# A change to a kernel

A Trainium2 kernel in raw Bass. Each change is traced through the code before it is run; then its result is given, and at the end why.

## The inputs

From the reference program:

~~~python
kernel_name = 'mk_decoder_preln_d1_seqx_r4_666b13'
~~~

The reference program's inputs, by name, type and shape:

~~~text
x: float32 [8, 512, 256]
ctx_1024: float32 [8, 512, 256]
mask_BxS2_bk0: bool [8, 512]
L0_attn_head_dim_mask: int32 [128]
L0_attn_w_q: float32 [256, 128]
L0_attn_w_k: float32 [256, 128]
L0_attn_w_v: float32 [256, 128]
L0_attn_w_o: float32 [128, 256]
L0_xattn_W: float32 [256, 256]
L0_xattn_b: float32 [256]
L0_ffn_w_gate: float32 [1024, 256]
L0_ffn_w_up: float32 [1024, 256]
L0_ffn_w_down: float32 [256, 1024]
~~~

## The kernel

This version passes the check below. Parts that the changes do not touch are left out, as marked.

~~~python
import itertools
import math
from contextlib import ExitStack
import concourse.bass as bass
from concourse import mybir
F32 = mybir.dt.float32
F32R = mybir.dt.float32r
BF16 = mybir.dt.bfloat16
F16 = mybir.dt.float16
I32 = mybir.dt.int32
ALU = mybir.AluOpType
ACT = mybir.ActivationFunctionType
AX = mybir.AxisListType
P = 128
EPS = 1e-5
AMAX_MIN = 1e-5
Q_MAX = 127.0
MASKED = -3.0e38
V_NORM = 16.0
F16_TOP = 2.0 ** 15
P_TOP = math.log(2.0 ** 12)
NORM_TOP = 2.0 ** -30
NORM_MIN = 1.0e-24
X_SCALE = 2.0 ** 11
PROJ_SCALE = 2.0 ** -15
ROUND = 1.5 * 2 ** 23
F16_BASE = 1536.0
F16_BITS = 0x6600
ROUND_F16 = ROUND + F16_BITS
STEP = 2.0 ** -24
A_FRONT = """Q/0 K/0 V/0 S0/0 S1/0 VT/0 YP0/0 S2/0 S3/0 P0/0 YP1/0 P1/0 SS/0 Q/1 P2/0 K/1 P3/0 V/1 H/0 YP0/1 VT/1
    S0/1 S1/1 Y0/0 S2/1 YP1/1 SS/1 Y1/0"""
A_NEXT = "S3/1 Q/2 K/2 H/1 Y0/1 Y1/1"
A_STEPS = "SS Q K YP0 V VT S0 S1 S2 YP1 S3 H Y0 Y1"
FRONT_BANKS = ["a0", "a1", "g", "e", "b0"]
FRONT_TURN = ["u", "d", "a0", "a1", "e", "g", "u", "d", "a0", "a1", "g"]
SECOND_BANKS = ["d", "a0", "b0", "u", "g", "d"]
NEXT_BANKS = ["a0", "a1"]
E_BANK = "e"
FIRST_SUM_BANK = "b0"
def a_heir(step, n):
    return "V" if n > 0 and step == "VT" else None
def a_tables():
    def keys(entries):
        return [(entry.split("/")[0], int(entry.split("/")[1])) for entry in entries]
    front, following = keys(A_FRONT.split()), keys(A_NEXT.split())
    later = [(step, n) for n in range(2, 8) for step in A_STEPS.split()]
    later = [key for key in later if key not in following]
    turns = [itertools.chain(FRONT_BANKS, itertools.cycle(FRONT_TURN)), iter(SECOND_BANKS), itertools.cycle(NEXT_BANKS)]
    place, banks, before, last = {}, {}, {}, {}
    for part, turn in zip((front, following, later), turns):
        for step, n in part:
            if a_heir(step, n):
                banks[step, n] = banks[a_heir(step, n), n]
            else:
                if step[:2] not in ("YP", "SS"):
                    place[step, n] = len(place)
                if step == "SS":
                    banks[step, n] = FIRST_SUM_BANK if n < 2 else E_BANK
                else:
                    banks[step, n] = E_BANK if part is later and step[:2] == "YP" else next(turn)
                before[step, n] = last.get(banks[step, n])
            last[banks[step, n]] = step, n
    return place, banks, before, last
# ... lines 65 to 70 stand in the diff
ACT_WHOLE = [("Q", 0), ("VT", 0), ("P0", 0), ("P2", 0)] + [("H", n) for n in range(8)]
DVE_WHOLE = [("K", 0), ("P1", 0), ("P3", 0)]
B_LO = ["XT0", "XT1"]
NBL = len(B_LO)
X_SLOTS = 4
AP_SLOTS = 4
YP_SLOTS = 2
C_SLOTS = 3
LAST = 7
POOL_O = [(7, t) for t in range(4)]
DVE_O = [(n, t) for n in range(8) for t in range(4) if (n, t) not in POOL_O]
POOL_DN = [(6, t) for t in range(4)] + [(7, t) for t in range(3)]
DVE_DN = [(n, t) for n in range(8) for t in range(4) if (n, t) not in POOL_DN]
DVE_SUMS = [2, 3, 4, 5]
ACT_SUMS = [m for m in range(6) if m not in DVE_SUMS]
SILU = [(6, j) for j in range(4, 8)] + [(7, j) for j in range(8)]
PE_ORDER = """
    W.sumQ/0 W.sumK/0 W.sumV/0 A.Q/0 A.K/0 A.V/0 W.r/0 A.S0/0 A.S1/0 W.ws/0 A.VT/0 A.S2/0 E.SS/0 A.S3/0 E.SS/1
    A.P0/0 E.YP0/0 A.P1/0 W.vs/0 E.YP1/0 A.Q/1 A.P2/0 A.K/1 A.P3/0 A.V/1 A.H/0 E.YP0/1 A.S0/1 A.S1/1 A.Y0/0 E.YP1/1
    A.S2/1 F.total/0 A.Y1/0 A.S3/1 A.Q/2 A.K/2 E.SS/2 B.XT0/0 B.XT1/0 A.H/1 B.XP0/0 B.XP1/0 A.Y0/1 A.Y1/1 B.S0/0
    B.S1/0 B.S2/0 B.S3/0 E.YP0/2 A.V/2 A.S0/2 B.O0/0 A.S1/2 A.S2/2 B.O1/0 A.S3/2 B.O2/0 B.O3/0 B.XT0/1 B.XT1/1
    E.YP1/2 B.XP0/1 B.XP1/1 A.H/2 B.S0/1 B.S1/1 A.Y0/2 C.u0/0 C.g0/0 B.S2/1 A.Y1/2 C.g1/0 E.SS/3 B.S3/1 A.Q/3 C.u1/0
    C.g2/0 A.K/3 C.u2/0 A.V/3 C.g3/0 B.O0/1 A.S0/3 C.g4/0 A.S1/3 B.O1/1 C.u3/0 C.g5/0 B.O2/1 B.O3/1 C.u4/0 A.S2/3
    B.XT0/2 B.XT1/2 A.S3/3 C.g6/0 E.YP0/3 C.u5/0 B.XP0/2 B.XP1/2 C.DN0/0 E.YP1/3 C.u6/0 C.g7/0 B.S0/2 C.u7/0 C.DN1/0
    C.g0/1 B.S1/2 B.S2/2 C.g1/1 C.u0/1 B.S3/2 E.SS/4 C.u1/1 A.H/3 C.g2/1 C.DN2/0 A.Y0/3 C.u2/1 C.DN3/0 C.g3/1 A.Y1/3
    C.u3/1 B.O0/2 C.g4/1 B.O1/2 C.u4/1 A.Q/4 C.g5/1 B.O2/2 C.u5/1 A.K/4 B.O3/2 A.V/4 B.XT0/3 C.g6/1 B.XT1/3 E.YP0/4
    C.u6/1 C.DN0/1 C.g7/1 A.S0/4 B.XP0/3 C.u7/1 B.XP1/3 E.YP1/4 C.DN1/1 A.S1/4 A.S2/4 C.g0/2 B.S0/3 A.S3/4 C.g1/2
    C.u0/2 C.DN2/1 B.S1/3 C.g2/2 B.S2/3 C.u1/2 B.S3/3 C.u2/2 C.g3/2 C.DN3/1 E.SS/5 A.H/4 C.u3/2 B.O0/3 A.Y0/4 A.Y1/4
    C.g4/2 C.u4/2 B.O1/3 C.g5/2 A.Q/5 A.K/5 C.g6/2 B.O2/3 C.u5/2 B.O3/3 B.XT0/4 C.u6/2 C.g7/2 B.XT1/4 C.DN0/2
    E.YP0/5 B.XP0/4 B.XP1/4 C.u7/2 A.V/5 C.DN1/2 B.S0/4 B.S1/4 C.g0/3 A.S0/5 B.S2/4 C.u0/3 A.S1/5 C.g1/3 A.S2/5
    C.u1/3 C.DN2/2 A.S3/5 C.g2/3 C.DN3/2 C.u2/3 B.S3/4 C.g3/3 B.O0/4 C.u3/3 E.YP1/5 C.g4/3 C.u4/3 B.O1/4 C.g5/3
    E.SS/6 A.H/5 C.g6/3 C.u5/3 C.DN0/3 A.Y0/5 A.Y1/5 B.O2/4 C.g7/3 A.Q/6 A.K/6 B.O3/4 A.V/6 A.S0/6 C.g0/4 B.XT0/5
    B.XT1/5 C.u6/3 C.DN1/3 A.S1/6 C.u7/3 A.S2/6 B.XP0/5 B.XP1/5 C.u0/4 C.g1/4 A.S3/6 E.YP0/6 C.DN2/3 B.S0/5 B.S1/5
    C.u1/4 C.DN3/3 C.g2/4 B.S2/5 C.u2/4 C.g3/4 B.S3/5 C.u3/4 A.H/6 E.YP1/6 A.Y0/6 A.Y1/6 C.g4/4 E.SS/7 A.Q/7 B.O0/5
    A.K/7 C.g5/4 B.O1/5 C.u4/4 C.g6/4 B.O2/5 B.O3/5 C.g7/4 B.XT0/6 B.XT1/6 C.u5/4 A.V/7 A.S0/7 B.XP0/6 B.XP1/6
    A.S1/7 A.S2/7 C.DN0/4 C.u6/4 C.g0/5 A.S3/7 B.S0/6 C.u7/4 B.S1/6 C.g1/5 B.S2/6 E.YP0/7 C.g2/5 C.u0/5 B.S3/6
    C.u1/5 C.g3/5 A.H/7 C.u2/5 C.DN1/4 C.u3/5 A.Y0/7 A.Y1/7 C.g4/5 C.u4/5 B.O0/6 C.DN2/4 B.O1/6 B.O2/6 C.g5/5 B.O3/6
    B.XT0/7 C.u5/5 B.XT1/7 C.g6/5 E.YP1/7 B.XP0/7 B.XP1/7 C.DN3/4 C.g7/5 C.u6/5 C.DN0/5 B.S0/7 B.S1/7 C.u7/5 B.S2/7
    B.S3/7 C.g0/6 C.u0/6 C.g1/6 C.DN1/5 C.u1/6 C.g2/6 B.O0/7 C.u2/6 C.g3/6 C.DN2/5 C.g4/6 C.u3/6 B.O1/7 B.O2/7
    C.g5/6 C.u4/6 C.g6/6 C.u5/6 C.DN3/5 B.O3/7 C.xT0/7 C.u6/6 C.g7/6 C.g0/7 C.u7/6 C.DN0/6 C.u0/7 C.xT1/7 C.g1/7
    C.u1/7 C.g2/7 C.DN1/6 C.g3/7 C.u2/7 C.u3/7 C.xT2/7 C.g4/7 C.u4/7 C.xT3/7 C.u5/7 C.g5/7 C.DN2/6 C.g6/7 C.hT0/7
    C.u6/7 C.g7/7 C.u7/7 C.DN3/6 C.hT1/7 C.DN0/7 C.hT2/7 C.DN1/7 C.hT3/7 C.DN2/7 C.DN3/7""".split()
ACT_ORDER = """
    A.xT0/1 W.qkv/0 A.xT1/1 A.Q/0 W.sq/0 W.r/0 E.sq/0 E.sq/1 A.VT/0 A.exp0/0 A.exp1/0 A.P0/0 W.hi/0 W.va/0 A.exp2/0
    E.YP0/0 E.hi/1 E.YP1/0 A.exp3/0 A.Q/1 A.P2/0 A.K/1 A.xT0/2 F.sum0/0 A.xT1/2 A.VT/1 F.sum1/0 A.H/0 W.wo/0 E.YP0/1
    E.hi/0 A.exp0/1 A.P0/1 E.YP1/1 A.exp1/1 A.P1/1 A.exp2/1 A.P2/1 A.exp3/1 A.P3/1 E.sq/2 A.K/2 B.norm0/0 B.norm1/0
    A.Q/2 B.XT0/0 E.hi/2 B.XT1/0 F.sign0/0 A.H/1 B.XP0/0 B.XP1/0 F.sign1/0 B.mask/0 B.exp0/0 B.P0/0 B.exp1/0 B.P1/0
    B.exp2/0 B.P2/0 F.sign2/0 B.exp3/0 B.mask/1 E.YP0/2 B.P3/0 A.VT/2 B.norm0/1 A.exp0/2 A.xT0/3 A.P0/2 A.exp1/2
    A.P1/2 B.norm1/1 A.exp2/2 A.P2/2 A.exp3/2 A.P3/2 B.XT0/1 B.XT1/1 C.norm0/0 F.sign3/0 A.xT1/3 B.XP0/1 B.XP1/1
    F.sign4/0 C.norm1/0 F.sign5/0 A.H/2 E.sq/3 B.exp0/1 B.P0/1 C.t0/0 E.YP1/2 B.exp1/1 C.t1/0 B.P1/1 B.exp2/1 B.P2/1
    A.Q/3 B.exp3/1 C.t2/0 B.P3/1 B.mask/2 A.K/3 E.hi/3 C.t3/0 A.VT/3 B.norm0/2 C.t4/0 A.xT0/4 A.xT1/4 C.t5/0
    A.exp0/3 A.exp1/3 A.P0/3 B.norm1/2 A.P1/3 C.hb1/0 B.XT0/2 B.XT1/2 C.norm0/1 E.YP0/3 C.t6/0 B.XP0/2 B.XP1/2
    C.norm1/1 A.exp2/3 C.t7/0 A.P2/3 A.exp3/3 A.P3/3 B.exp0/2 C.t0/1 E.sq/4 B.P0/2 E.YP1/3 C.t1/1 C.hb3/0 B.exp1/2
    B.P1/2 B.exp2/2 B.P2/2 A.H/3 C.t2/1 B.exp3/2 B.P3/2 C.t3/1 E.hi/4 B.mask/3 C.t4/1 A.Q/4 C.t5/1 B.norm0/3 C.hb1/1
    B.norm1/3 A.xT0/5 A.K/4 B.XT0/3 C.t6/1 B.XT1/3 A.xT1/5 C.norm0/2 E.YP0/4 C.norm1/2 C.t7/1 B.XP0/3 A.VT/4 B.XP1/3
    A.exp0/4 A.P0/4 C.hb3/1 C.t0/2 A.exp1/4 A.P1/4 A.exp2/4 C.t1/2 A.P2/4 A.exp3/4 A.P3/4 B.exp0/3 C.t2/2 B.P0/3
    E.YP1/4 E.sq/5 B.exp1/3 B.P1/3 C.t3/2 B.exp2/3 B.P2/3 B.mask/4 A.H/4 B.exp3/3 B.P3/3 E.hi/5 C.t4/2 C.hb1/2
    C.t5/2 C.t6/2 B.norm0/4 B.norm1/4 C.norm0/3 B.XT0/4 A.K/5 A.Q/5 B.XT1/4 C.t7/2 E.YP0/5 B.XP0/4 B.XP1/4 C.norm1/3
    A.xT0/6 E.sq/6 C.hb3/2 A.xT1/6 A.VT/5 B.exp0/4 C.t0/3 B.P0/4 B.exp1/4 B.P1/4 A.exp0/5 C.t1/3 A.P0/5 A.exp1/5
    A.exp2/5 A.P1/5 C.t2/3 A.P2/5 A.exp3/5 A.P3/5 C.t3/3 B.exp2/4 B.exp3/4 B.P2/4 C.t4/3 E.YP1/5 C.t5/3 B.P3/4
    C.norm0/4 A.H/5 C.t6/3 B.mask/5 C.hb1/3 A.Q/6 E.hi/6 A.K/6 C.t7/3 B.norm0/5 B.norm1/5 A.xT0/7 A.VT/6 C.t0/4
    B.XT0/5 B.XT1/5 A.exp0/6 A.P0/6 C.norm1/4 A.exp1/6 A.P1/6 B.XP0/5 B.XP1/5 C.hb3/3 A.exp2/6 C.t1/4 A.P2/6
    A.exp3/6 A.P3/6 B.exp0/5 B.P0/5 C.t2/4 A.xT1/7 E.sq/7 B.exp1/5 C.t3/4 E.YP0/6 B.P1/5 B.exp2/5 B.P2/5 A.H/6
    B.exp3/5 E.YP1/6 C.t4/4 B.P3/5 C.t5/4 A.Q/7 A.K/7 C.t6/4 B.norm0/6 B.norm1/6 C.norm0/5 C.t7/4 B.XT0/6 B.XT1/6
    E.hi/7 C.hb1/4 A.VT/7 B.mask/6 B.XP0/6 B.XP1/6 A.exp0/7 A.P0/7 C.t0/5 A.exp1/7 A.P1/7 A.exp2/7 A.P2/7 A.exp3/7
    A.P3/7 C.t1/5 C.norm1/5 B.exp0/6 C.t2/5 B.exp1/6 B.P0/6 B.P1/6 B.exp2/6 B.P2/6 C.t3/5 C.hb3/4 A.H/7 B.exp3/6
    B.P3/6 E.YP0/7 C.t4/5 B.mask/7 B.norm0/7 B.norm1/7 C.t5/5 B.XT0/7 B.XT1/7 C.norm0/6 C.t6/5 E.YP1/7 B.XP0/7
    B.XP1/7 C.hb1/5 C.t7/5 C.norm1/6 B.exp0/7 B.P0/7 B.exp1/7 B.P1/7 B.exp2/7 B.P2/7 C.t0/6 B.exp3/7 C.t1/6 B.P3/7
    C.hb3/5 B.mv0/7 C.t2/6 C.t3/6 C.norm0/7 B.mv1/7 C.t4/6 B.mv2/7 C.t5/6 C.hb1/6 C.xq0/7 C.t6/6 C.norm1/7 B.mv3/7
    C.cx0/7 C.norm2/7 C.t7/6 C.t0/7 C.xq1/7 C.mv0/6 C.norm3/7 C.cx1/7 C.t1/7 C.hb3/6 C.t2/7 C.xq2/7 C.t3/7 C.cx2/7
    C.xq3/7 C.t4/7 C.mv1/6 C.cx3/7 C.t5/7 C.mv2/6 C.t6/7 C.t7/7 C.ch0/7 C.mv3/6 C.ch1/7 C.mv0/7 C.ch2/7 C.mv1/7
    C.ch3/7 C.mv2/7""".split()
DVE_ORDER = """
    W.centreQ/0 W.centreK/0 W.centreV/0 A.bn0/0 A.bn1/0 A.ag0/0 A.ag1/0 W.rs/0 A.K/0 A.bn0/1 A.bn1/1 A.ag0/1 A.V/0
    A.S0/0 W.wx/0 A.S1/0 A.ag1/1 A.N0/0 A.N1/0 E.sx/0 E.sx/1 A.S2/0 A.N2/0 W.split/0 W.lo/0 A.P1/0 F.sum2/0 A.S3/0
    A.N3/0 F.sum3/0 A.Q/1 W.wo0/0 A.P3/0 W.vc/0 A.V/1 A.VT/1 A.K/1 F.sum4/0 F.sum5/0 A.inv/0 A.S0/1 A.N0/1 A.Y0/0
    A.S1/1 B.bn0/0 A.N1/1 A.S2/1 B.ag0/0 A.Y1/0 A.N2/1 B.bn1/0 A.S3/1 F.sc0/0 A.N3/1 B.ag1/0 F.sc1/0 E.sx/2 A.K/2
    A.Q/2 B.XT0/0 B.XT1/0 A.inv/1 A.bn0/2 A.bn1/2 A.ag0/2 A.ag1/2 B.S0/0 B.N0/0 B.S1/0 B.N1/0 B.S2/0 B.N2/0 A.Y0/1
    B.S3/0 B.bn0/1 F.sc2/0 B.ag0/1 B.N3/0 A.Y1/1 B.bn1/1 B.ag1/1 A.V/2 A.S0/2 A.VT/2 B.inv/0 A.N0/2 F.sc3/0 A.bn0/3
    A.S1/2 A.N1/2 B.O0/0 A.S2/2 B.O1/0 C.bn0/0 A.N2/2 C.bn1/0 C.ag0/0 A.S3/2 B.O2/0 A.N3/2 A.bn1/3 A.ag0/3 B.O3/0
# ... lines 151 to 228 left out
def decoder_layer(nc, x, x_t, ctx, ctx_t, mask, w_qkv, w_o_b_mask, W, w_gate, w_up, w_down, out):
    B, S = mask.shape
# ... lines 231 to 239 left out
    with ExitStack() as stack:
# ... lines 241 to 246 left out
        ones = sb("ones", [P, P], F32)
# ... lines 248 to 348 left out
        def bank(name, dt=F32, n=512):
            return stack.enter_context(nc.psum_tensor(name, [P, n], dt))
        a0_bank, a1_bank, b0_bank, b1_bank = bank("a0_bank"), bank("a1_bank"), bank("b0_bank"), bank("b1_bank")
        e_bank, g_bank, u_bank, d_bank = bank("e_bank"), bank("g_bank"), bank("u_bank"), bank("d_bank")
# ... lines 353 to 355 left out
        def a_bank(step, n):
            return banks[A_BANK[step, n]]
# ... lines 358 to 367 left out
        c_squares, c_sums, c_norms, c_powers, c_factors = (sem(f"c_{s}") for s in ("squares", "sums", "norms", "powers", "factors"))
# ... lines 369 to 381 left out
        v_abs, v_sums, v_steps = sem("v_abs"), sem("v_sums"), sem("v_steps")
        v16_loaded, p16_loaded = sem("v16_loaded"), sem("p16_loaded")
        a_filled, a_his, a_los, a_p_los = sem("a_filled"), sem("a_his"), sem("a_los"), sem("a_p_los")
# ... lines 385 to 461 left out
        def _(sp):
            def load_x(n):
                if n > 1:
                    sp.wait_ge(x_loaded, (n - 1) * 16)
                if n == 2:
                    sp.wait_ge(a_filled, a_rank("H", 0))
# ... lines 468 to 505 left out
            def transpose_v(n):
# ... lines 507 to 509 left out
                if n > 2:
                    sp.wait_ge(a_filled, a_rank("H", n - 2))
                sp.dma_start(v16T[:, n % 2], v16[:, :], transpose=True).then_inc(v16_loaded, 16)
            def transpose_p(t, n):
                sp.wait_ge(a_p_los, T * (n - 1) + t + 1)
                if n > 1:
                    sp.wait_ge(a_filled, a_rank("H", n - 1))
# ... lines 517 to 594 left out
        def _(pool):
            pool.memset(ones[:, :], 1.0).then_inc(consts_set, 1)
# ... lines 597 to 693 left out
            def rstd(stream, half, n):
                two = slice(2 * half, 2 * half + 2)
                mv, mvs, var, out_, rstds, shift, shifts, xns = {"B": (b_mv, b_mvs, b_var, b_rstd, b_rstds, b_shift, b_shifts, b_xns),
# ... lines 697 to 705 left out
                pool.tensor_tensor(out_[:, two], var[:, two], neg_half[:, two], ALU.pow).then_inc(rstds, 1)
                pool.wait_ge(rstds, 4 * n + 2 * half + 2)
                for t in (2 * half, 2 * half + 1):
                    last = pool.tensor_scalar(shift[:, t:t + 1], mv[:, t, 0:1], out_[:, t:t + 1], -1.0, ALU.mult, ALU.mult)
# ... lines 710 to 767 left out
            def step(stream, name, n):
# ... lines 769 to 792 left out
                elif name[:2] == "XP":
# ... lines 794 to 817 left out
        def _(act):
# ... lines 819 to 823 left out
            def a_hi(step, n):
                src = a_p[:, (T * n + int(step[1])) % AP_SLOTS, :] if n > 0 and step[0] == "P" else a_bank(step, n)
                dst = {"K": k_hi[:, :], "VT": v16[:, 0:S], "H": hT[:, :]}
# ... lines 827 to 849 left out
                elif n > 0 and step == "H":
                    if n == 1:
                        act.wait_ge(v_steps, 2)
                    act.activation(dst[step], src[:, :], ACT.Copy, scale=v_range[:, :]).then_inc(a_his, 1)
                else:
                    act.activation(dst[step], src[:, :], ACT.Copy).then_inc(a_his, 1)
# ... lines 856 to 892 left out
            def yp_relu(c, n):
# ... lines 894 to 901 left out
                act.activation(e_relu[:, :], a_bank(f"YP{c}", n)[:, :], ACT.Relu, scale=scale, bias=b)
                act.activation(yp_hi[:, n % YP_SLOTS, c, :], a_bank(f"YP{c}", n)[:, :], ACT.Relu, scale=scale, bias=b).then_inc(e_relus, 1)
            def xp_relu(c, n):
                act.wait_ge(b_filled, b_rank(f"XP{c}", n))
# ... lines 906 to 926 left out
            def square_ctx(n):
# ... lines 928 to 933 left out
                act.activation(c16[:, n % C_SLOTS, 0, :], (ctx_raw if n else b_xn)[:, :, :].rearrange("p t d -> p (t d)"), ACT.Square,
                               accum_out=c_ss[:, n:n + 1]).then_inc(c_squares, 1)
# ... lines 936 to 994 left out
            def prep_sign(m):
                j, half = m // 2, slice((m % 2) * F, (m % 2 + 1) * F)
                if j > 0:
                    act.wait_ge(a_filled, a_rank(("S3", "H")[j - 1], 0))
# ... lines 999 to 1002 left out
            def step(stream, name, n):
# ... lines 1004 to 1064 left out
                elif name[:2] == "XP":
# ... lines 1066 to 1072 left out
        def _(pe):
            def product3(dst, l_hi, l_lo, r_hi, r_lo, first, last):
                pe.matmul(dst, l_hi, r_hi, start=first, stop=False)
                pe.matmul(dst, l_hi, r_lo, start=False, stop=False)
                return pe.matmul(dst, l_lo, r_hi, start=False, stop=last)
            def project_first(dst, step):
                w = "QKV".index(step)
                pe.wait_ge(qkv_centred, w + 1)
                for c in range(DC):
                    if step == "Q":
                        pe.wait_ge(xT0_loaded[c], 16)
                    mm = pe.matmul(dst[:, :], wqkv_raw[:, c, w, :], xT_first[:, c, :], start=c == 0, stop=c == DC - 1)
                return mm
            def a_read(step, n):
                if step == "V":
                    pe.wait_ge(vT_copied, 1)
                elif step == "SS":
                    pe.wait_ge(c_norms, n + 1)
                elif step[:2] == "YP":
                    pe.wait_ge(e_relus, DC * n + int(step[2]) + 1)
                elif step[0] == "S":
                    pe.wait_ge(a_maxed, T * n + int(step[1]) + 1)
                elif step[0] == "Y":
                    pe.wait_ge(a_added, 2 * n + int(step[1]) + 1)
                elif (step, n) in ACT_WHOLE:
                    pe.wait_ge(a_his, a_hi_rank(step, n))
                else:
                    pe.wait_ge(a_los, a_lo_rank(step, n))
            def a_step(step, n):
                dst = a_bank(step, n)
                if A_BEFORE[step, n]:
                    a_read(*A_BEFORE[step, n])
                if step in ("V", "Q", "K") and n == 0:
                    mm = project_first(dst, step)
                elif step in ("V", "Q", "K"):
                    if n == 1 and step == "Q":
                        pe.wait_ge(qkv_split, 1)
                    if step == "Q":
                        pe.wait_ge(xT_split, DC * n)
                    w = "QKV".index(step)
                    for c in range(DC):
                        mm = product3(dst[:, :], wqkv_hi[:, c, w, :], wqkv_lo[:, c, w, :],
                                      a_xT_hi[:, c, :], a_xT_lo[:, c, :], c == 0, c == DC - 1)
                elif step == "VT":
                    pe.wait_ge(vT_copied, 1)
                    for t in range(T):
                        mm = pe.transpose(dst[:, t * P:(t + 1) * P], vT[:, t * P:(t + 1) * P], ident[:, :])
                elif step[0] == "S":
                    t = int(step[1])
                    if t == 0:
                        pe.wait_ge(a_los, a_lo_rank("K", n))
                    if n == 0:
                        pe.wait_ge(a_his, a_hi_rank("Q", 0))
                    cols = slice(t * P, (t + 1) * P)
                    if n == 0:
                        mm = pe.matmul(dst[:, :], q_first[:, cols], k_first, start=True, stop=True)
                    else:
                        mm = product3(dst[:, :], q_hi[:, cols], q_lo[:, cols], k_hi[:, :], k_lo[:, :], True, True)
                elif step[0] == "P":
                    t = int(step[1])
                    pe.wait_ge(a_exped, T * n + t + 1)
                    for kc in range(T):
                        mm = pe.transpose(dst[:, kc * P:(kc + 1) * P], a_p[:, (T * n + t) % AP_SLOTS, kc * P:(kc + 1) * P], ident[:, :])
                elif step == "H":
                    if n == 0:
                        pe.wait_ge(a_los, a_lo_rank("P3", 0))
                        pe.wait_ge(a_his, a_hi_rank("P2", 0))
                    else:
                        pe.wait_ge(v16_loaded, 16 * n)
                        pe.wait_ge(p16_loaded, 16 * T * n)
                    for kc in range(T):
                        if n == 0:
                            mm = pe.matmul(dst[:, :], v_first[:, kc * DH:(kc + 1) * DH], pT_first[:, kc, :], start=kc == 0, stop=kc == T - 1)
                            continue
                        mm = product3(dst[:, :], v16T[:, n % 2, kc, :], v16T[:, n % 2, T + kc, :], p16T[:, :, kc, :], p16T[:, :, T + kc, :],
                                      kc == 0, kc == T - 1)
                else:
                    pe.wait_ge(a_his, a_hi_rank("H", n))
                    if n == 0:
                        pe.wait_ge(wo_masked, 1)
                    for half in range(2):
                        cols = slice((2 * int(step[1]) + half) * P, (2 * int(step[1]) + half + 1) * P)
                        mm = pe.matmul(dst[:, half * D:(half + 1) * D], hT[:, cols], wo[:, :], start=True, stop=True)
                mm.then_inc(a_filled, 1)
            def e_step(c, n):
                dst = a_bank(f"YP{c}", n)
                if A_BEFORE[f"YP{c}", n]:
                    a_read(*A_BEFORE[f"YP{c}", n])
                if n == 0 and c == 0:
                    pe.wait_ge(W_loaded, 16)
# ... lines 1163 to 1168 stand in the diff
                    if n == 0:
                        mm = pe.matmul(dst[:, :], W_raw[:, k * D + c * P:k * D + (c + 1) * P], ctxT_first[:, k, :], start=k == 0, stop=k == DC - 1)
                        continue
# ... lines 1172 to 1181 stand in the diff
                t = int(step[-1])
                if step[:2] == "XT":
                    if n > 0:
                        pe.wait_ge(*o_read(2 + t, n - 1))
                    elif t == 1:
# ... lines 1187 to 1199 stand in the diff
                                      b_T16[:, 0, c, :], b_T16[:, 1, c, :], c == 0, c == DC - 1)
                elif step[0] == "S":
                    if t < 2:
                        pe.wait_ge(b_relu_los, DC * n + 2)
                        pe.wait_ge(e_relu_los, DC * n + 2)
                    else:
                        pe.wait_ge(b_maxed, T * n + t - 1)
                    cols = slice(t * P, (t + 1) * P)
                    for c in range(DC):
                        mm = product3(dst[:, :], xp_hi[:, c, cols], xp_lo[:, c, cols], yp_hi[:, n % YP_SLOTS, c, :], yp_lo[:, n % YP_SLOTS, c, :],
                                      c == 0, c == DC - 1)
                else:
                    pe.wait_ge(b_p16_loaded[t], 16 * n + 16)
                    if t == 0:
                        pe.wait_ge(c_los, c_rank(n))
                    if t < 2:
                        pe.wait_ge(b_maxed, T * n + t + 3)
                    else:
                        pe.wait_ge(*o_read(t - 2, n))
                    hi, lo = (c16[:, n % C_SLOTS, part, :].rearrange("p (t d) -> p t d", t=T) for part in range(2))
                    for kc in range(T):
                        mm = product3(dst[:, 0:D], b_p16T[:, t, kc, :], b_p16T[:, t, T + kc, :], hi[:, kc, :], lo[:, kc, :], kc == 0, kc == T - 1)
                mm.then_inc(b_filled, 1)
            def transpose_last_x(t):
                pe.wait_ge(last_rounds, t + 1)
                pe.wait_ge(ident16_set, 1)
                a_read(*A_LAST["e"])
                if t > 0:
                    pe.wait_ge(last_xqT_set, t)
                for c in range(DC):
                    mm = pe.transpose(last_xqT_bank[:, t * D + c * P:t * D + (c + 1) * P], low_half(c_xn[:, t, c * P:(c + 1) * P]), ident16[:, :])
                mm.then_inc(last_xqT_filled, 1)
            def transpose_last_h(t):
                if t < T - 1:
                    pe.wait_ge(h_rounds, t + 1)
                if t < 2:
                    pe.wait_ge(*o_read(t + 2, LAST))
                else:
                    pe.wait_ge(last_hT_set, t - 1)
                for f in range(FC):
                    if t == T - 1 and f % 4 == 0:
                        pe.wait_ge(last_h_rounds, f // 4 + 1)
                    if t == T - 1 and f == 4:
                        pe.wait_ge(last_xqT_set, T)
                    dst = last_xqT_bank if t == T - 1 and f > 3 else last_hT_bank[t % 2]
                    mm = pe.transpose(dst[:, f * P:(f + 1) * P], low_half(h_tile(t, LAST)[:, f * P:(f + 1) * P]), ident16[:, :])
                    if f % 4 == 3:
                        mm.then_inc(last_hT_filled, 1)
            def c_step(step, n):
                if step[:2] == "xT":
                    transpose_last_x(int(step[2]))
                elif step[:2] == "hT":
                    transpose_last_h(int(step[2]))
                elif step[0] in "gu":
                    j = int(step[1])
                    t, cols = j // 2, slice((j % 2) * HALF, (j % 2 + 1) * HALF)
                    read = g_read if step[0] == "g" else h_ready
                    if n == 0 and j == 0:
                        pe.wait_ge(w_ternary, 6)
                        a_read(*A_LAST[step[0]])
                    if n == LAST and j % 2 == 0:
                        pe.wait_ge(last_xqT_set, t + 1)
                    elif n < LAST and j % T == 0:
                        pe.wait_ge(xqT_loaded[j // T], 16 * n + 16)
                    if n >= B - 2 and j > 1:
                        pe.wait_ge(*read(j - 2, n))
                    elif n == B - 2 and j == 1:
                        pe.wait_ge(a_added, 2 * B)
                    elif n == B - 2:
                        pe.wait_ge(*read(2 * T - 1, n - 1))
                    elif n == LAST:
                        pe.wait_ge(*read(2 * T - 2 + j, n - 1))
                    elif j > 0:
                        pe.wait_ge(*read(j - 1, n))
                    elif n > 0:
                        pe.wait_ge(*read(2 * T - 1, n - 1))
                    dst, w = gu_bank(step[0], j, n), gateT if step[0] == "g" else upT
                    for c in range(DC):
                        mm = pe.matmul(dst, xqT[:, t * DC + c, :], w[:, c, cols], start=c == 0, stop=c == DC - 1)
                    mm.then_inc(g_filled if step[0] == "g" else u_filled, 1)
                else:
# ... lines 1281 to 1292 left out
                    else:
                        a_read(*A_LAST["d"])
# ... lines 1295 to 1300 left out
            for _ in range(WARM_UP):
                pe.matmul(b0_bank[:, 0:P], ones[:, :], ones[:, :], start=True, stop=True)
            pe.wait_ge(consts_set, 9)
            def step(stream, name, n):
                if name[:3] == "sum":
                    pe.wait_ge(qkvo_loaded, 16)
                    w = "QKV".index(name[3])
                    for c in range(DC):
                        mm = pe.matmul(sum_bank[w][:, 0:DH], ones[:, :], wqkv_raw[:, c, w, :], start=c == 0, stop=c == DC - 1)
                    mm.then_inc(qkv_sums, 1)
                elif name == "r":
                    pe.wait_ge(r0_spread, 1)
                    pe.wait_ge(qkv_centred, 3)
                    pe.matmul(b1_bank[:, :], ones[:, :], vT[:, :], start=True, stop=True).then_inc(r0_filled, 1)
                elif name == "ws":
                    pe.wait_ge(W_squared, 1)
                    pe.wait_ge(r0_set, 1)
                    pe.matmul(b1_bank[:, 0:1], ones[:, :], w_ss[:, 0:1], start=True, stop=False)
                    pe.matmul(b1_bank[:, 0:1], ones[:, :], w_ss[:, 1:2], start=False, stop=True).then_inc(W_summed, 1)
                elif name == "SS":
                    sum_squares(n)
                elif name == "vs":
                    pe.wait_ge(v_abs, 1)
                    pe.wait_ge(W_normed, 1)
                    for c in range(DC):
                        mm = pe.matmul(b1_bank[:, 0:DH], ones[:, :], vT[:, c * DH:(c + 1) * DH], start=c == 0, stop=c == DC - 1)
                    mm.then_inc(v_sums, 1)
                elif name == "total":
# ... lines 1329 to 1332 left out
                    for half in range(2):
                        mm = pe.matmul(b1_bank[:, 0:3], ones[:, :], w_sum[:, half, :], start=half == 0, stop=half == 1)
# ... lines 1335 to 1345 left out
        def _(dve):
# ... lines 1347 to 1431 left out
            def a_part(step, n):
                src = a_bank(step, n) if step[0] != "N" else None
# ... lines 1434 to 1440 left out
                elif step in A_LO:
                    dve.wait_ge(a_his, a_hi_rank(step, n))
                    pairs = {"K": (k_hi[:, :], k_lo[:, :])}
                    if step == "Q":
                        last = dve.scalar_tensor_tensor(q_lo[:, :].rearrange("d (t p) -> d t p", t=T), src[:, :].rearrange("d (p t) -> d t p", t=T),
                                                        SCALE, f32(q_hi[:, :].rearrange("d (t p) -> d t p", t=T)), ALU.mult, ALU.subtract)
                    elif step == "VT":
                        last = dve.tensor_tensor(v16[:, S:2 * S], src[:, :], v16[:, 0:S], ALU.subtract)
                    else:
                        hi, lo = pairs[step]
                        if n > 0 and step == "H":
                            last = dve.scalar_tensor_tensor(lo, src[:, :], v_range[:, :], f32(hi), ALU.mult, ALU.subtract)
                        else:
                            last = dve.tensor_tensor(lo, src[:, :], f32(hi), ALU.subtract)
# ... lines 1455 to 1481 left out
                else:
# ... lines 1483 to 1485 left out
                    for half in range(2):
                        t = 2 * y + half
                        last = dve.scalar_tensor_tensor(x_tile(n, t), src[:, half * D:(half + 1) * D], a_inv[:, t:t + 1],
# ... lines 1489 to 1603 left out
            def centre(w):
                dve.wait_ge(qkv_sums, w + 1)
                for c in range(DC):
                    raw = wqkv_raw[:, c, w, :]
                    last = dve.scalar_tensor_tensor(raw, sum_bank[w][:, 0:DH], -1.0 / D, raw, ALU.mult, ALU.add)
# ... lines 1609 to 1629 left out
            def norm_ctx(n):
                dve.wait_ge(c_sums, n + 1)
                dve.tensor_scalar(c_x[:, n, :], a_bank("SS", n)[:, 0:1].broadcast_to((P, 2)), NORM_TOP, NORM_TOP, ALU.mult, ALU.add).then_inc(c_norms, 1)
# ... lines 1633 to 1719 left out
~~~

## The check

Each version is built for the chip and then run in the instruction-level simulator with its race detector on. The run must end, and the outputs must be finite and agree with the reference within bounds. A version can fail by a data race, a semaphore race, a deadlock, NaN or inf, wrong values, a read of memory that it has not written, or a refusal by the build. The simulator fills memory that was never written with NaN and refuses most reads of bytes that still belong to an earlier tile.

## Change 1, to the kernel above

~~~diff
--- before.py
+++ after.py
@@ -65,6 +65,7 @@
 A_PLACE, A_BANK, A_BEFORE, A_LAST = a_tables()
 B_STEPS = ["XT0", "XT1", "XP0", "XP1", "S0", "S1", "S2", "S3", "O0", "O1", "O2", "O3"]
 WARM_UP = 6
+KEEP_WARM = {"YP": 9, "SS": 5, "XT": 5, "half": 5, "XP": 3}
 B_APART = 3
 NB = len(B_STEPS)
 A_LO = ["Q", "K", "VT", "P0", "P1", "P2", "P3", "H"]
@@ -1163,6 +1164,8 @@
                     pe.wait_ge(ctxT0_loaded, 16)
                 elif n > 0:
                     pe.wait_ge(W_split, 1)
+                    if n == 1 and c == 0:
+                        keep_warm("YP", dst[:, 0:P])
                     pe.wait_ge(c16T_loaded[0], 16 * n)
                     pe.wait_ge(c16T_loaded[1], 16 * n)
                 for k in range(DC):
@@ -1172,10 +1175,15 @@
                     mm = product3(dst[:, :], w16[:, 0, k, c * P:(c + 1) * P], w16[:, 1, k, c * P:(c + 1) * P],
                                   c16T_chunks[:, 0, k], c16T_chunks[:, 1, k], k == 0, k == DC - 1)
                 mm.then_inc(e_filled, 1)
+            def keep_warm(place, out_):
+                for _ in range(KEEP_WARM[place]):
+                    pe.matmul(out_, ones[:, :], ones[:, :], start=True, stop=True)
             def sum_squares(n):
-                pe.wait_ge(c_squares, n + 1)
                 if A_BEFORE["SS", n]:
                     a_read(*A_BEFORE["SS", n])
+                if n == 2:
+                    keep_warm("SS", a_bank("SS", n)[:, 0:P])
+                pe.wait_ge(c_squares, n + 1)
                 pe.matmul(a_bank("SS", n)[:, 0:1], ones[:, :], c_ss[:, n:n + 1], start=True, stop=True).then_inc(c_sums, 1)
             def b_step(step, n):
                 dst = b_bank[B_STEPS.index(step) % 2]
@@ -1187,13 +1195,18 @@
                         pe.wait_ge(scale_steps, 1)
                     else:
                         a_read(*A_LAST["b0"])
+                        keep_warm("XT", dst[:, 0:P])
                     for s in range(T):
+                        if t == 0 and s == 2 and n == 0:
+                            keep_warm("half", dst[:, 2 * P:3 * P])
                         if t == 0 and s % 2 == 0:
                             pe.wait_ge(b_xns, 2 * n + s // 2 + 1)
                         mm = pe.transpose(dst[:, s * P:(s + 1) * P], b_xn[:, s, t * P:(t + 1) * P], ident[:, :])
                 elif step[:2] == "XP":
                     if n == 0 and t == 0:
                         pe.wait_ge(W_split, 1)
+                        a_read(*A_BEFORE["H", 1])
+                        keep_warm("XP", a_bank("H", 1)[:, 0:P])
                     pe.wait_ge(b_los, b_lo_rank("XT1", n))
                     for c in range(DC):
                         mm = product3(dst[:, :], w16[:, 0, c, t * P:(t + 1) * P], w16[:, 1, c, t * P:(t + 1) * P],
~~~

### Trace

1. The diff, hunk by hunk.
- Hunk 1 adds the dictionary `KEEP_WARM`, with counts 9, 5, 5, 5, 3.
- Hunk 2, `e_step`: at n=1, c=0, nine matmuls go into `dst[:, 0:P]`, the bank of YP0/1, after the `W_split` wait and before the two `c16T_loaded` waits.
- Hunk 3 defines `keep_warm`. In `sum_squares` it moves the `c_squares` wait after the `a_read`. At n=2 it adds five matmuls into the bank of SS/2.
- Hunk 4, XT0/0: five matmuls into `dst[:, 0:P]`, and five more into `dst[:, 2*P:3*P]` before s=2.
- Hunk 5, XP0/0: adds `a_read(*A_BEFORE["H", 1])` and three matmuls into the bank of H/1, columns 0 to 127.

2. Names and operands. `keep_warm` is a local of the same PE function and is looked up when the steps are emitted, so its use in `e_step`, above its definition, resolves. All five keys exist. `ones` is a [128,128] F32 SBUF tile, already used as both operands of the warm-up matmuls. It is set by the Pool memset, and PE waits `consts_set` 9 before the steps. The output is 128 fp32 columns, 512 bytes inside one 2 KiB bank. These are legal, and every value written is 128.0, which is finite.

3. Banks, by running `a_tables`.
- The first five turns give Q/0 a0, K/0 a1, V/0 g, S0/0 e, S1/0 b0.
- The turn then gives VT/0 u, YP0/0 d, S2/0 a0, S3/0 a1, P0/0 e, YP1/0 g, P1/0 u, Q/1 d, P2/0 a0, K/1 a1, P3/0 g.
- It wraps: V/1 u (VT/1 inherits u), H/0 d, YP0/1 a0, S0/1 a1, S1/1 e, Y0/0 g, S2/1 u, YP1/1 d, Y1/0 a0. SS/0 and SS/1 use b0.
- The next part gives S3/1 d, Q/2 a0, K/2 b0, H/1 u, Y0/1 g, Y1/1 d. SS/2 is on e.
- So `A_BEFORE["YP0",1]` = P2/0, `A_BEFORE["SS",2]` = S1/1, `A_LAST["b0"]` = K/2, and `A_BEFORE["H",1]` = S2/1.

4. YP filler. Could it land on unread P2/0 data in a0? `a_read("P2", 0)` finds the pair in `ACT_WHOLE` and waits `a_his` for that rank, ahead of the filler. No PE step between P2/0 and YP0/1 writes a0. The real product then begins with `first` true at k=0 and covers the whole bank, so the 128s do not remain. Closed by that `a_his` wait and the start flag.

5. SS move. All values of n now wait in the other order, but the real matmul still follows both waits. For n=0 these are `a_maxed` >= 2 and `c_squares` >= 1; for n=7, `e_relus` and `c_squares` >= 8. At n=2 the filler follows only `a_maxed` >= 4+1+1 = 6. Formerly `c_squares` >= 3 also put the write behind `A.exp1/1` on ACT, since `E.sq/2` is later in `ACT_ORDER`. Could exp still be reading e?

6. Test of step 5. S0/2 is on a1, S1/2 on a0 and S2/2 on a1. S2/2 overwrites S0/2 after only `a_maxed` >= 9 and waits for no exp in `a_step`. SS/0 likewise overwrites S1/0 after `a_maxed` >= 2 and `c_squares` >= 1, and `E.sq/0` precedes the exps on ACT. The P transposes take their exponentials from `a_p` in SBUF. The exp input is therefore not the score bank, and `a_maxed` covers its last read. The real SS matmul has start=True on column 0, the only column that `norm_ctx` reads. That one closes.

7. XT filler. The n=0, t=0 branch waits `a_read("K", 2)`, that is, `a_los` at K/2's rank. The DVE lo part itself waits for `a_his`, so both readers of b0 are finished. The "half" filler writes columns 256 to 383 while columns 0 to 255 hold the transposes s=0 and s=1. The Trainium skill's PSUM page says a first-matmul flag clears bits over the bank but not data, so those columns keep their values. The s=2 transpose then has to overwrite columns 256 to 383. P0/0's transposes overwrite e after S0/0 with its bits set, and that result could only be right if they overwrite. Readers wait `b_filled`, incremented after s=3. No loss here.

8. XP filler. The target is `a_bank("H", 1)`, bank u. `a_read("S2", 1)` waits `a_maxed` >= 4+2+1 = 7, which guards the bank before H/1 is written. The PE order reads `E.SS/2 B.XT0/0 B.XT1/0 A.H/1 B.XP0/0 B.XP1/0 A.Y0/1`. Is H/1 already in the bank by then? Yes. `A.H/1` precedes `B.XP0/0`, it has itself waited `a_maxed` >= 7 through its own `A_BEFORE`, and it ends with `mm.then_inc(a_filled, 1)`. The new wait is thus already met and orders nothing against H/1's reader.

9. The reader. `("H", n)` is in `ACT_WHOLE` for every n, and ACT runs `act.activation(dst[step], src[:, :], ACT.Copy, scale=v_range[:, :]).then_inc(a_his, 1)` with src = bank u, all 512 columns. Its place is `F.sign0/0 A.H/1 B.XP0/0`. The first PE wait on this `a_his` rank is in Y0/1, after XP0/0. Between the last H/1 matmul and the filler, PE waits only for `W_split`, which YP0/1 has already waited for, and `a_maxed` 7. The `b_los` wait for XT1/0 comes after the filler, and it would not cover the H/1 copy in any case.

10. Consequence. Three writes of 128.0 into u[:, 0:128] and the ACT read of the same bytes have no order between them. The skill's PSUM page also names a PE write beside a ScalarE read of one bank and quadrant as a collision. If the filler lands first, columns 0 to 127 of `hT` take 128 times the scale, so Y0/1 is wrong as well. The missing order is there on every schedule.

11. Weighing. The fillers on a0, e and b0 stand behind waits that cover the last reader. The one on u uses the guard for the time before H/1 although it is issued after H/1. The race detector should report the PE write against the ACT read before any output comparison. Wrong values are the second symptom. No added wait can deadlock, since each is already satisfied by an earlier PE step. The forecast is a data race on bank u.

Verdict before the run: it fails with a data race (chance of passing: 3 in 100).

### Result

The version failed with a data race.

~~~text
PsumBankConflict: PSUM bank conflict (core 0): Activation READ(u_bank) and the earlier PE WRITE(u_bank) both use PSUM bank 6, partitions 0-31, and nothing orders them: the earlier instruction is PE instruction #165 and engine Activation is only synchronized with PE instructions through #162.
Prior Instruction I-3080 :  PE Matmult out=[dt.float32@u_bank_set:[[512, 128], [1, 128]]] in=[dt.float32@ones_set:[[128, 128], [1, 128]], dt.float32@ones_set:[[128, 128], [1, 128]]] start_tensor_calc=True stop_tensor_calc=True tile_size=(128, 128) tile_position=(0, 0) 
Current Instruction I-1766 : ACT Activation wait:S[v_steps]>=2 out=[dt.float32@hT_set:[[512, 128], [1, 512]]] in=[dt.float32@u_bank_set:[[512, 128], [1, 512]], 0, dt.float32@v_range_set:[[1, 128], [1, 1]], 0] func=ActivationFunctionType.Copy  update:S[a_his]++1
~~~

## Trying a fix

Steps 8 to 10 found it. PE #165, I-3080, is a `keep_warm` write to `u_bank`; Activation I-1766 copies H/1, synchronized only through #162. The filler needs a bank whose last reader is covered: the next step's, Y0/1, on g, guarded by Y0/0's `a_added` wait.

~~~diff
--- before.py
+++ after.py
@@ -1206,6 +1206,6 @@
                     if n == 0 and t == 0:
                         pe.wait_ge(W_split, 1)
-                        a_read(*A_BEFORE["H", 1])
-                        keep_warm("XP", a_bank("H", 1)[:, 0:P])
+                        a_read(*A_BEFORE["Y0", 1])
+                        keep_warm("XP", a_bank("Y0", 1)[:, 0:P])
                     pe.wait_ge(b_los, b_lo_rank("XT1", n))
                     for c in range(DC):
~~~

Bank g holds Y0/0 until DVE finishes with it, and `a_added` >= 1 covers that. No PE step writes g between Y0/0 and the filler, and Y0/1 later overwrites both halves with `start=True`. Y0/1 already uses the same wait, and its producer lies before `B.XT0/0` in `DVE_ORDER`, so deadlock is unlikely. The remaining risk is a fault in another filler or in left-out code that the first error hid. Chance of passing: 90 in 100.

The patched version passed the check.

The run confirms that moving the XP filler to bank g removes the race, in the simulator only, since the patched version was not run on a chip. The patch cures the fault and keeps all three filler matmuls without making PE wait for H/1's copy. It gives up only the choice of u. That `a_added` >= 1 follows both reads of Y0/0 rests partly on left-out lines. Bank d, behind Y1/1's own guard, is another candidate.

## Why change 1 failed

The rule comes from the message and from the PSUM page: a PE write and a ScalarE read of one bank and quadrant must be ordered. Before the change no PE step wrote u between H/1 and that copy, and the likely next user, `C.u0/0`, first runs `a_read(*A_LAST["u"])`, which is H/1's own `a_his` wait.

A chip is at risk too: the page says that accesses which overlap in time raise `PSUM_COLLISION`, and that the colliding reads mostly get wrong data.

The trace in hindsight. The forecast was right, and for the right cause. Step 9 decided it, and step 8 supplied the bank and the spent guard.

False: step 1 labels the XP0/0 edit "Hunk 5", but the diff has four hunks, and the XT and XP edits share the fourth. The slip does not touch the argument.

The banks of step 3 recount correctly. Steps 5 and 6 infer the exp input, whose lines are left out, and step 7 takes `b_bank` and the transposes' overwriting from indirect evidence. The patched version keeps the YP, SS, XT and half fillers and passes, so the check found no fault in them. That holds for the simulator only, and no run tested any of them alone.

To carry over. When a dummy matmul is added into a borrowed PSUM bank, find the bank's last tenant at that point in the PE order and check that PE has already waited, directly or through another engine's wait, for something that comes after every reader of that tenant. A wait that covers only the readers of the tenant's predecessor is not enough.
